# A change to a kernel

A Trainium2 kernel in raw Bass. Each change is traced through the code before it is run; then its result is given, and at the end why.

## The inputs

From the reference program:

~~~python
kernel_name = 'mk_adj_ffn_d1_adj_r2_87bd6e'
~~~

The reference program's inputs, by name, type and shape:

~~~text
x: float32 [4096, 512]
adj: float32 [4096, 4096]
L0_gnn_W_q: float32 [512, 512]
L0_gnn_b_q: float32 [512]
L0_gnn_W_k: float32 [512, 512]
L0_gnn_b_k: float32 [512]
L0_gnn_W_v: float32 [512, 512]
L0_gnn_b_v: float32 [512]
L0_ffn_routing_token: float32 [512]
L0_ffn_gamma_light: float32 [512]
L0_ffn_w1_light: float32 [512, 256]
L0_ffn_b1_light: float32 [256]
L0_ffn_w2_light: float32 [256, 512]
L0_ffn_b2_light: float32 [512]
L0_ffn_gamma_heavy: float32 [512]
L0_ffn_w1_heavy: float32 [512, 2048]
L0_ffn_b1_heavy: float32 [2048]
L0_ffn_w2_heavy: float32 [2048, 512]
L0_ffn_b2_heavy: float32 [512]
~~~

## The kernel

This version passes the check below. Parts that the changes do not touch are left out, as marked.

~~~python
from contextlib import ExitStack
import numpy as np
import concourse.bass as bass
from concourse import mybir
ALU = mybir.AluOpType
ACT = mybir.ActivationFunctionType
AX_X = mybir.AxisListType.X
F32 = mybir.dt.float32
F16 = mybir.dt.float16
I32 = mybir.dt.int32
U32 = mybir.dt.uint32
P = 128
# ... lines 13 to 32 left out
HALF = NT // 2
# ... lines 34 to 39 left out
TILES = [b for g in MEMBERS for b in g] + [HALF + b for g in reversed(MEMBERS) for b in g]
K_OF = [TILE_K[b % HALF] for b in TILES]
# ... lines 42 to 68 left out
        if K_OF[u] > FIRST:
            chain.step(last)
            chain.step(dve.match_replace(keep["spare"][:, :], top_keys[:, u, 0:FIRST], rk[:, TILES[u], 0:KEYS], 0.0))
            last = dve.max(top_keys[:, u, FIRST:MOST], keep["spare"][:, :])
    chain.step(last)
    chain.step(dve.tensor_scalar(keep["valid"][:, mine, :], top_keys[:, mine, :], 0.0, None, ALU.is_gt))
    return dve.tensor_scalar(keep["idx"][:, mine, :], top_keys[:, mine, :], -1.0, 0.0, ALU.add, ALU.max)
def count_classes(dve, chain, w, h):
    mine = slice(h * HALF, (h + 1) * HALF)
    chain.step(dve.tensor_scalar(w["dcap"][:, :], w["deg"][:, mine], float(CLASSES - 1), None, ALU.min))
    return dve.tensor_tensor(w["hot"][:, :, :], w["dcap"][:, :].unsqueeze(1).broadcast_to([P, CLASSES, HALF]),
                             w["class_f"][:, :].unsqueeze(2).broadcast_to([P, CLASSES, HALF]), ALU.is_equal)
def prefix_classes(pe, keep, ps, h):
    flat = keep["ranking"]["hot"][:, :, :].rearrange("p c i -> p (c i)")
    pe.matmul(ps[:, 0, :], keep["before"][:, :], flat, start=True, stop=True)
    return pe.matmul(ps[:, 1, :], keep["ones16"][:, :], flat, start=True, stop=True)
def rank_tokens(dve, chain, w, ps, h):
    mine = slice(h * HALF, (h + 1) * HALF)
    run, spots, rank_f, rank_i = w["run"], w["spots"], w["rank_f"], w["rank_i"]
    chain.step(dve.tensor_tensor_scan(run[:, 1:], w["ones256"][:, :], ps[:, 1, :], 0.0, ALU.mult, ALU.add))
    chain.step(dve.tensor_tensor(spots[:, :], run[:, 0:2 * P], ps[:, 0, :], ALU.add))
    chain.step(dve.tensor_tensor(spots[:, :], spots[:, :], w["hot"][:, :, :].rearrange("p c i -> p (c i)"), ALU.mult))
    chain.step(dve.tensor_reduce(rank_f[:, mine], spots[:, :].rearrange("p (c i) -> p i c", c=CLASSES), AX_X, ALU.add))
    chain.step(dve.tensor_copy(rank_i[:, mine], rank_f[:, mine]))
    dve.tensor_scalar(w["row_f"][:, :], rank_f[:, mine], float(HALF), float(h * HALF * P), ALU.mult, ALU.add)
    chain.step(dve.tensor_single_scalar(w["rank_tile"][:, :], rank_i[:, mine], 7, ALU.logical_shift_right))
    chain.step(dve.tensor_tensor(w["beyond"][:, h], run[:, HALF:HALF * CLASSES:HALF], w["caps"][:, :], ALU.is_gt))
    return dve.scalar_tensor_tensor(rank_i[:, mine], w["rank_tile"][:, :], float(1 - HALF * P), w["row_f"][:, :], ALU.mult, ALU.add)
def scatter_record(pool, w, ranktab, t):
    return pool.indirect_dma_start(out=ranktab, out_offset=bass.IndirectOffsetOnAxis(ap=w["rank_i"][:, t:t + 1], axis=0),
                                   in_=w["rec"][:, t, :], in_offset=None)
def gnn_ffn_kernel(nc, x, adj, wq, bq, wk, bk, wv_t, bv, rtok, gl, w1l, b1l, w2l, b2l,
                   gh, w1h, b1h, w2h, b2h, out):
    qytab = nc.dram_tensor("qytab", (N, 2 * D), F32).ap()
    qtab, ytab = qytab[:, 0:D], qytab[:, D:2 * D]
    qcopy = nc.dram_tensor("qcopy", (N, D), F32).ap()
    ranktab = nc.dram_tensor("ranktab", (N, REC), F32).ap()
    nattab = nc.dram_tensor("nattab", (N, 2), F32).ap()
    x1tab = nc.dram_tensor("x1tab", (N, D), F32).ap()
    y2ttab = nc.dram_tensor("y2ttab", (NT, P, KC * 2 * P), F16).ap()
    with ExitStack() as ctx:
        def sb(name, shape, dt, c=ctx):
            return c.enter_context(nc.sbuf_tensor(name, shape, dt))
        keep = {
            "wv": sb("wv", [P, KC, 2, D], F16), "bvw": sb("bvw", [P, D], F16), "b2w": sb("b2w", [P, D], F16), "ym": sb("ym", [32, D], F16),
            "ident": sb("ident", [P, P], F32), "ident16": sb("ident16", [P, P], F16),
            "zeros": sb("zeros", [P, D], F16), "ones16": sb("ones16", [P, P], F16), "c64": sb("c64", [P, P], F16),
            "ones": sb("ones_f", [P, P], F32), "before": sb("before", [P, P], F16),
            "shares": sb("shares", [P, NT, 2], F32), "tok": sb("tok", [P, NT], I32), "cs": sb("cs", [P, NT], F32),
            "overflow": sb("overflow", [P, 1], I32), "token_no": sb("token_no", [P, NT], I32),
            "w1l": sb("w1l_hl", [P, 2, KC, HL], F16), "w2l": sb("w2l_hl", [P, 2, HL // P, D], F16),
            "b1l": sb("b1l_sb", [P, HL // P], F32), "b1h": sb("b1h_sb", [P, HH // P], F32),
            "gain_h": sb("gain_h", [P, KC], F32),
        }
        keep["s"] = keep["shares"][:, :, 0]
        sem = Semaphores(nc)
        with ExitStack() as listing:
            def rows(name, shape, dt):
                return sb(name, shape, dt, listing)
            lists = {
                **keep,
                "rk": rows("rk", [P, NT, REC], F32), "top_keys": rows("top_keys", [P, NT, MOST], F32), "spare": rows("spare", [P, KEYS], F32),
                "idx": rows("idx", [P, NT, MOST], I32), "valid": rows("valid", [P, NT, MOST], F32),
                "ranking": {
                    "rec": rows("rec", [P, NT, REC], F32), "deg": rows("deg", [P, NT], F32), "listed": rows("listed", [P, NG], F32),
                    "class_f": rows("class_f", [P, CLASSES], F32), "caps": rows("caps", [P, CLASSES - 1], F32),
                    "dcap": rows("dcap", [P, HALF], F32), "hot": rows("hot", [P, CLASSES, HALF], F16),
                    "run": rows("run", [P, 2 * P + 1], F32), "spots": rows("spots", [P, 2 * P], F32), "ones256": rows("ones256", [P, 2 * P], F32),
                    "rank_f": rows("rank_f", [P, NT], F32), "rank_i": rows("rank_i", [P, NT], I32),
                    "row_f": rows("row_f", [P, HALF], F32), "rank_tile": rows("rank_tile", [P, HALF], I32),
                    "beyond": rows("beyond", [P, 2, CLASSES - 1], F32), "facts": rows("over_facts", [P, 4], F32), "over": rows("over", [P, 2], F32),
                },
            }
            scan_and_project(nc, lists, x, adj, wq, bq, wk, bk, wv_t, bv, gl, w1l, w2l, gh, b1l, b2l, b1h,
                             ytab, qtab, ranktab, sem)
            sem.done()
            attend_listed(nc, lists, rtok, qytab, ranktab, nattab, x1tab, y2ttab, sem)
        sem.done()
        overflow = nc.values_load(keep["overflow"][0:1, 0:1], min_val=0, max_val=P)
        with nc.If(overflow > 0):
# ... lines 149 to 160 stand in the diff
def scan_and_project(nc, keep, x, adj, wq, bq, wk, bk, wv_t, bv, gl, w1l, w2l, gh, b1l, b2l, b1h,
                     ytab, qtab, ranktab, sem):
    with ExitStack() as ctx:
        def sb(name, shape, dt):
            return ctx.enter_context(nc.sbuf_tensor(name, shape, dt))
        def pb(name, shape, dt):
            return ctx.enter_context(nc.psum_tensor(name, shape, dt))
        def sems(*names):
            return [sem(n) for n in names]
        adj_sb = sb("adj_sb", [P, ADJ, SEGS, SEG + FIRST], F32)
        xg = sb("xg", [P, 2, GROUP, D], F32)
        wq_sb, wk_sb = (sb(n, [P, KC, D], F32) for n in ("wq_sb", "wk_sb"))
        wv_sb, w1l_raw, w2l_raw = wq_sb, wk_sb[:, 0:2, :].rearrange("p a (b n) -> p (a b) n", n=HL), wk_sb[:, 2:4, :]
        bq_sb, bk_sb, gl_sb, gh_sb, gain_l, u32 = (sb(n, [P, KC], F32) for n in ("bq_sb", "bk_sb", "gl_sb", "gh_sb", "gain_l", "u32"))
        bq_wide = sb("bq_wide", [P, KC, P], F32)
        bv_sb, b2_sb, half_row = sb("bv_sb", [P, D], F32), sb("b2_sb", [P, D], F32), sb("half_row", [P, 3, D], F16)
        m32 = sb("m32", [P, 2, D], F32)
        m_hl, u_hl = sb("m_hl", [P, KC, 2, D], F16), sb("u_hl", [P, KC, 2], F16)
        wrow, c_ms = sb("wrow", [P, D], F16), sb("c_ms", [P, P], F16)
        c0 = sb("c0", [P, 1], F32)
        w = keep["ranking"]
        rec, deg, listed = w["rec"], w["deg"], w["listed"]
        ones8, half_pow = sb("ones8", [P, FIRST], F32), sb("half_pow", [P, 1], F32)
        jbase_i, jbase = sb("jbase_i", [P, KEYS], I32), sb("jbase", [P, KEYS], F32)
        class_i, third = sb("class_i", [P, CLASSES], I32), sb("third", [P, 1], F32)
        part_i, hi_mask, lo_mask = sb("part_i", [P, 1], I32), sb("hi_mask", [P, 1], F32), sb("lo_mask", [P, 1], F32)
        stats, mv = sb("stats", [P, 2, GROUP, 6], F32), sb("mv", [P, 2, GROUP, 2], F32)
        var_eps, rstd = sb("var_eps", [P, 2, GROUP], F32), sb("rstd", [P, 2, GROUP], F32)
        y32 = sb("y32", [P, 4, D], F32)
        y_rows = sb("y_rows", [P, 3, 2, D], F16)
        y_t = sb("y_t", [P, 3, 2, KC, P], F16)
        q32 = sb("q32", [P, 4, D], F32)
        c_part = sb("c_part", [P, 2, GROUP], F32)
        counted_junk = sb("counted_junk", [P, N], F16)
        raw = sb("raw", [P, 2, GROUP, KEYS], U32)
        spot = sb("spot", [P, GROUP, KEYS], F32)
        ym_hi, ym_lo, ym_part = (sb(n, [32, D], F16) for n in ("ym_hi", "ym_lo", "ym_part"))
        ps_q = [pb(f"ps_q{i}", [P, D], F32) for i in range(2)]
        ps_t = [pb(f"ps_t{i}", [P, 2 * KC, P], F16) for i in range(2)]
        ps_v = pb("ps_v", [P, 16 + 2 * GROUP], F32)
        ps_c = [pb("ps_c", [P, GROUP, 2], F32), ps_v[:, 16:].rearrange("p (s e) -> p s e", s=GROUP)]
        ps_y = pb("ps_y", [P, D], F32)
        ps_r = pb("ps_r", [P, 2, 2 * P], F32)
        qk_in, bqk_in, gains_in, bv_in, wv_in, light_in, biases_in = sems(
            "qk_in", "bqk_in", "gains_in", "bv_in", "wv_in", "light_in", "biases_in")
        x_in, adj_in = [sem("x_in0"), sem("x_in1")], [sem(f"adj_in{r}") for r in range(ADJ)]
        y_out, q_out = [sem(f"y_out{r}") for r in range(4)], [sem(f"q_out{r}") for r in range(4)]
        rank_out, rk_in = sem("rank_out0"), sem("rk_in0")
        pool0, consts, dve0, act0 = sems("pool0", "consts", "dve0", "act0")
        bq_ready, m_done, m_copied, m_ready, vec_done, w_done, w_high, rows_ready, u_ready = sems(
            "bq_ready", "m_done", "m_copied", "m_ready", "vec_done", "w_done", "w_high", "rows_ready", "u_ready")
        split_high, split_low = sems("split_high", "split_low")
        scanned, entries_counted, keyed = sems("scanned", "entries_counted", "keyed")
        var_ready, rstd_ready, y_ready, rows_high, rows_low, rows_used = sems(
            "var_ready", "rstd_ready", "y_ready", "rows_high", "rows_low", "rows_used")
        t_full, t_left, q_full, q_left, c_full, c_read = sems("t_full", "t_left", "q_full", "q_left", "c_full", "c_read")
        class_ready, prefixed, ranked = sems("class_ready", "prefixed", "ranked")
        summed, mean_high, noted, mean_rows, idx_ready, prep = sems("summed", "mean_high", "noted", "mean_rows", "idx_ready0", "prep0")
        x_groups = x.rearrange("(g s p) d -> g p s d", s=GROUP, p=P)
        adj_tiles = adj.rearrange("(t p) (r j) -> t p r j", p=P, r=SEGS)
        rank_halves = ranktab.rearrange("(h p b) n -> h p (b n)", h=2, p=P)
        y_tiles, q_tiles = ytab.rearrange("(t p) d -> t p d", p=P), qtab.rearrange("(t p) d -> t p d", p=P)
        with nc.Block() as block:
            @block.sync
            def _(sp):
                def load_x(g):
                    wait(sp, y_ready, GROUP * (g - 1))
                    sp.dma_start(xg[:, g % 2], x_groups[g]).then_inc(x_in[g % 2], 16)
                def load_adj(t):
                    wait(sp, scanned, t - ADJ + 1)
                    wait(sp, entries_counted, t - ADJ + 1)
                    sp.dma_start(adj_sb[:, t % ADJ, :, 0:SEG], adj_tiles[t]).then_inc(adj_in[t % ADJ], 16)
                def store_y(t):
                    sp.wait_ge(y_ready, t + 1)
                    sp.dma_start(y_tiles[t], y32[:, t % 4]).then_inc(y_out[t % 4], 16)
                def store_q(t):
                    sp.wait_ge(q_left, t + 1)
                    sp.dma_start(q_tiles[t], q32[:, t % 4]).then_inc(q_out[t % 4], 16)
                sp.dma_start(wk_sb[:, :, :], wk.rearrange("(c p) k -> p c k", p=P)).then_inc(qk_in, 16)
                sp.dma_start(wq_sb[:, :, :], wq.rearrange("(c p) k -> p c k", p=P)).then_inc(qk_in, 16)
# ... lines 241 to 253 left out
                for step in range(STEPS):
# ... lines 255 to 264 left out
                            sp.dma_start(t[:, :], s.rearrange("(c p) -> p c", p=P),
                                         allow_slow_non_contiguous=True).then_inc(biases_in, 16)
                    for t in x_at(step):
                        store_y(t)
                        if t % GROUP == GROUP - 1 and t // GROUP + 2 < NG:
                            load_x(t // GROUP + 2)
                    for t in x_at(step - 3):
                        store_q(t)
                    if step == RECORDS0_STEP:
                        sp.wait_ge(rank_out, 16 * HALF)
                        sp.dma_start(keep["rk"][:, 0:HALF, :].rearrange("p b n -> p (b n)"), rank_halves[0]).then_inc(rk_in, 16)
                for t in x_at(STEPS - 3) + x_at(STEPS - 2) + x_at(STEPS - 1):
                    store_q(t)
                sp.wait_ge(biases_in, 32)
                for r in range(4):
                    sp.wait_ge(y_out[r], 16 * NT // 4)
                    sp.wait_ge(q_out[r], 16 * NT // 4)
            @block.gpsimd
            def _(pool):
                ch = Chain(pool, pool0)
                pool.memset(adj_sb[:, :, :, SEG:SEG + FIRST], 1.0).then_inc(consts, 1)
                pool.memset(ones8[:, :], 1.0).then_inc(consts, 1)
                ch.step(pool.memset(keep["ident"][:, :], 0.0))
                ch.step(pool.affine_select(out=keep["ident"][:, :], in_=keep["ident"][:, :], compare_op=ALU.not_equal,
                                           fill=1.0, base=0, pattern=[[-1, P]], channel_multiplier=1))
                pool.tensor_copy(keep["ident16"][:, :], keep["ident"][:, :])
                pool.memset(keep["ones16"][:, :], 1.0)
                pool.memset(keep["c64"][:, :], YS)
                pool.memset(c_ms[:, :], MS)
                pool.memset(wrow[:, :], 0.0)
                pool.memset(keep["bvw"][:, :], 0.0)
                pool.memset(keep["b2w"][:, :], 0.0)
                pool.memset(half_pow[:, :], -0.5)
                pool.memset(keep["zeros"][:, :], 0.0).then_inc(consts, 1)
                pool.memset(keep["ones"][:, :], 1.0)
                pool.memset(w["ones256"][:, :], 1.0)
                pool.iota(jbase_i[:, :], pattern=[[2 * SEG, SEGS], [0, FIRST]], base=2, channel_multiplier=0)
                pool.iota(class_i[:, :], pattern=[[-1, CLASSES]], base=CLASSES - 1, channel_multiplier=0)
                pool.iota(part_i[:, :], pattern=[[0, 1]], base=0, channel_multiplier=1)
                pool.iota(keep["token_no"][:, :], pattern=[[P, NT]], base=0, channel_multiplier=1)
                for c in range(CLASSES - 1):
                    pool.memset(w["caps"][:, c:c + 1], float(room(CLASSES - 1 - c)))
                ch.step(pool.memset(keep["before"][:, :], 1.0))
                pool.affine_select(out=keep["before"][:, :], in_=keep["before"][:, :], compare_op=ALU.is_gt, fill=0.0, base=0,
                                   pattern=[[1, P]], channel_multiplier=-1).then_inc(consts, 1)
                def powers(g):
                    pool.wait_ge(var_ready, g + 1)
                    pool.tensor_tensor(rstd[:, g % 2], var_eps[:, g % 2], half_pow[:, :].broadcast_to([P, GROUP]),
                                       ALU.pow).then_inc(rstd_ready, 1)
                def normalise(t):
                    g, s = t // GROUP, t % GROUP
                    if s == 0:
                        powers(g)
                        pool.wait_ge(rstd_ready, g + 1)
                    wait(pool, y_out[t % 4], 16 * (t // 4))
                    wait(pool, rows_high, t - 3)
                    wait(pool, rows_low, t - 3)
                    pool.tensor_scalar(y32[:, t % 4], xg[:, g % 2, s], mv[:, g % 2, s, 0:1], rstd[:, g % 2, s:s + 1],
                                       ALU.subtract, ALU.mult).then_inc(y_ready, 1)
                def low_rows(t):
                    pool.wait_ge(rows_high, t + 1)
                    pool.tensor_tensor(y_rows[:, t % 3, 1, :], y32[:, t % 4], y_rows[:, t % 3, 0, :],
                                       ALU.subtract).then_inc(rows_low, 1)
                def low_wv():
                    pool.wait_ge(split_high, 1)
                    pool.tensor_tensor(keep["wv"][:, :, 1, :], wv_sb[:, :, :], keep["wv"][:, :, 0, :], ALU.subtract).then_inc(split_low, 1)
                def low_light():
                    pool.wait_ge(split_high, 2)
                    pool.tensor_tensor(keep["w1l"][:, 1], w1l_raw[:, :, :], keep["w1l"][:, 0], ALU.subtract).then_inc(split_low, 1)
                    pool.wait_ge(split_high, 3)
                    pool.tensor_tensor(keep["w2l"][:, 1], w2l_raw[:, :, :], keep["w2l"][:, 0], ALU.subtract).then_inc(split_low, 1)
                def scatter(t):
                    if t == 0:
                        pool.wait_ge(ranked, 1)
                        pool.wait_ge(keyed, HALF // GROUP)
                        pool.wait_ge(c_read, HALF // GROUP)
                        pool.wait_ge(noted, 1)
                    scatter_record(pool, w, ranktab, t).then_inc(rank_out, 16)
                normalise(0)
                for t in range(NT):
# ... lines 345 to 358 stand in the diff
                ch = Chain(dve, dve0)
                def statistics(g):
                    dve.wait_ge(x_in[g % 2], 16 * (g // 2 + 1))
                    wait(dve, y_ready, GROUP * (g - 1))
                    for s in range(GROUP):
                        last = dve.bn_stats(stats[:, g % 2, s], xg[:, g % 2, s])
                    ch.step(last)
                    for s in range(GROUP):
                        last = dve.bn_aggr(mv[:, g % 2, s], stats[:, g % 2, s])
                    ch.step(last)
                    dve.tensor_scalar(var_eps[:, g % 2], mv[:, g % 2, :, 1], EPS_LN, 1.0 / (YS * YS), ALU.add,
                                      ALU.mult).then_inc(var_ready, 1)
                def undo(g):
                    mine = slice(g * GROUP, (g + 1) * GROUP)
                    dve.wait_ge(rstd_ready, g + 1)
                    dve.tensor_copy(rec[:, mine, MEAN], mv[:, g % 2, :, 0])
                    dve.reciprocal(rec[:, mine, SIGMA], rstd[:, g % 2])
                def scan(t):
                    dve.wait_ge(adj_in[t % ADJ], 16 * (t // ADJ + 1))
                    for r in range(SEGS):
                        last = dve.max_index(raw[:, t // GROUP % 2, t % GROUP, r * FIRST:(r + 1) * FIRST], ones8[:, :],
                                             adj_sb[:, t % ADJ, r, :])
                    last.then_inc(scanned, 1)
                def keys(g):
                    dve.wait_ge(scanned, GROUP * (g + 1))
                    ch.step(dve.scalar_tensor_tensor(spot[:, :, :], raw[:, g % 2], 2.0, jbase[:, :].unsqueeze(1).broadcast_to([P, GROUP, KEYS]),
                                                     ALU.mult, ALU.add))
                    mine = rec[:, g * GROUP:(g + 1) * GROUP, 0:KEYS]
                    dve.scalar_tensor_tensor(mine, raw[:, g % 2], float(SEG), spot[:, :, :], ALU.is_lt, ALU.mult).then_inc(keyed, 1)
                    dve.wait_ge(keyed, g + 1)
                    ch.step(dve.tensor_scalar(spot[:, :, :], mine, 0.0, None, ALU.is_gt, ALU.add, accum_out=listed[:, g:g + 1]))
                def low_m(kc):
                    dve.wait_ge(m_copied, 2 * kc + 2)
                    dve.tensor_tensor(m_hl[:, kc, 1, :], m32[:, kc % 2, :], m_hl[:, kc, 0, :], ALU.subtract).then_inc(m_ready, 1)
                def vectors():
                    dve.wait_ge(vec_done, 1)
                    dve.tensor_scalar(c0[:, :], ps_v[:, 8:9], ZS, None, ALU.mult)
                    ch.step(dve.tensor_scalar(u32[:, :], ps_v[:, 0:4], MS, None, ALU.mult))
                    ch.step(dve.tensor_copy(u_hl[:, :, 0], u32[:, :]))
                    dve.tensor_tensor(u_hl[:, :, 1], u32[:, :], u_hl[:, :, 0], ALU.subtract).then_inc(u_ready, 1)
                    dve.wait_ge(w_high, 2)
                    dve.scalar_tensor_tensor(wrow[32:33, :], ps_r[32:33, :, :].rearrange("p a b -> p (a b)"), YS, half_row[32:33, 0, :],
                                             ALU.mult, ALU.subtract).then_inc(rows_ready, 1)
                def shift(g):
                    dve.wait_ge(c_full, g + 1)
                    ch.step(dve.tensor_scalar(c_part[:, g % 2], ps_c[g % 2][:, :, 0], ZS / (YS * MS), c0[:, 0:1], ALU.mult, ALU.add))
                    dve.scalar_tensor_tensor(rec[:, g * GROUP:(g + 1) * GROUP, SHIFT], ps_c[g % 2][:, :, 1], ZS / (YS * MS),
                                             c_part[:, g % 2], ALU.mult, ALU.add).then_inc(c_read, 1)
                dve.wait_ge(consts, 4)
                dve.tensor_copy(jbase[:, :], jbase_i[:, :])
                dve.tensor_copy(w["class_f"][:, :], class_i[:, :])
                dve.tensor_copy(rec[:, :, TOKEN], keep["token_no"][:, :]).then_inc(noted, 1)
                dve.tensor_copy(keep["shares"][:, :, 1], keep["token_no"][:, :])
                dve.tensor_scalar(hi_mask[:, :], part_i[:, :], 0.0, None, ALU.is_equal)
                dve.tensor_scalar(lo_mask[:, :], part_i[:, :], 1.0, None, ALU.is_equal)
                dve.memset(w["run"][:, 0:1], 0.0)
                dve.memset(keep["top_keys"][:, :, :], 0.0)
                ch.step(dve.tensor_scalar(third[:, :], part_i[:, :], 2.0, None, ALU.is_equal))
                ch.step(dve.tensor_tensor(hi_mask[:, :], hi_mask[:, :], third[:, :], ALU.add))
                for step in range(STEPS):
                    if step < NT:
                        scan(step)
                    if step == 0:
                        dve.wait_ge(bqk_in, 32)
                        dve.tensor_copy(bq_wide[:, :, :], bq_sb[:, :].unsqueeze(2).broadcast_to([P, KC, P])).then_inc(bq_ready, 1)
                        statistics(0)
                        low_m(0)
                        low_m(1)
                    if step == 1:
                        low_m(2)
                        low_m(3)
                    if step == 2:
                        vectors()
                    if step == 3:
                        dve.wait_ge(gains_in, 32)
                        dve.tensor_scalar(keep["gain_h"][:, :], gh_sb[:, :], YS, None, ALU.mult)
                        dve.tensor_scalar(gain_l[:, :], gl_sb[:, :], YS, None, ALU.mult).then_inc(u_ready, 1)
                        dve.wait_ge(w_high, 6)
                        dve.scalar_tensor_tensor(keep["bvw"][32:33, :], bv_sb[32:33, :], YS, half_row[32:33, 1, :],
                                                 ALU.mult, ALU.subtract).then_inc(rows_ready, 1)
# ... lines 439 to 442 left out
                    for t in x_at(step + 2):
                        if t % GROUP == 0 and t > 0:
                            statistics(t // GROUP)
                    for t in x_at(step):
                        if t % GROUP == GROUP - 1:
                            undo(t // GROUP)
                    for t in x_at(step - 3):
                        if t % GROUP == GROUP - 1:
                            shift(t // GROUP)
                    if step == RANK0_STEP:
                        dve.wait_ge(entries_counted, HALF)
                        count_classes(dve, ch, w, 0).then_inc(class_ready, 1)
                    if step == RANK0_STEP + 2:
                        dve.wait_ge(prefixed, 1)
                        rank_tokens(dve, ch, w, ps_r, 0).then_inc(ranked, 1)
                dve.wait_ge(rk_in, 16)
                dve.tensor_copy(keep["tok"][:, 0:HALF], keep["rk"][:, 0:HALF, TOKEN])
                for g in range(NG // 2):
                    choose_rows(dve, ch, keep, g).then_inc(idx_ready, 1)
                dve.wait_ge(mean_high, 1)
                ch.step(dve.scalar_tensor_tensor(ym_lo[:, :], ps_y[0:32, :], 1.0 / N, ym_hi[:, :], ALU.mult, ALU.subtract))
                ch.step(dve.tensor_scalar(ym_part[:, :], ym_hi[:, :], hi_mask[0:32, :], None, ALU.mult))
                dve.scalar_tensor_tensor(keep["ym"][:, :], ym_lo[:, :], lo_mask[0:32, :], ym_part[:, :], ALU.mult, ALU.add)
                for t in x_at(STEPS - 3) + x_at(STEPS - 2) + x_at(STEPS - 1):
                    if t % GROUP == GROUP - 1:
                        shift(t // GROUP)
                dve.wait_ge(c_read, NG)
                dve.tensor_copy(keep["cs"][:, :], rec[:, :, SHIFT])
            @block.scalar
            def _(act):
                ch = Chain(act, act0)
                def leave_m(kc):
                    act.wait_ge(m_done, kc + 1)
                    wait(act, m_ready, kc - 1)
                    act.activation(m32[:, kc % 2, :], ps_q[kc % 2][:, :], ACT.Copy, scale=MS).then_inc(m_copied, 1)
                    act.wait_ge(m_copied, 2 * kc + 1)
                    act.activation(m_hl[:, kc, 0, :], m32[:, kc % 2, :], ACT.Copy).then_inc(m_copied, 1)
                def count(t):
                    act.wait_ge(adj_in[t % ADJ], 16 * (t // ADJ + 1))
                    wait(act, entries_counted, t)
                    act.activation(counted_junk[:, :].rearrange("p (r j) -> p r j", r=SEGS), adj_sb[:, t % ADJ, :, 0:SEG].bitcast(U32),
                                   ACT.Sign, accum_out=deg[:, t:t + 1]).then_inc(entries_counted, 1)
                def high_rows(t):
                    act.wait_ge(y_ready, t + 1)
                    wait(act, rows_used, t - 2)
                    act.activation(y_rows[:, t % 3, 0, :], y32[:, t % 4], ACT.Copy).then_inc(rows_high, 1)
                def leave_turned(t):
                    act.wait_ge(t_full, t + 1)
                    wait(act, q_full, t - 2)
                    act.activation(y_t[:, t % 3].rearrange("p e k t -> p (e k t)"), ps_t[t % 2][:, :, :].rearrange("p m t -> p (m t)"),
                                   ACT.Copy).then_inc(t_left, 1)
                def leave_q(t):
                    act.wait_ge(q_full, t + 1)
                    wait(act, q_out[t % 4], 16 * (t // 4))
                    act.activation(q32[:, t % 4], ps_q[t % 2][:, :], ACT.Copy, scale=1.0 / MS).then_inc(q_left, 1)
                def high_bias_rows():
                    act.wait_ge(w_done, 1)
                    act.wait_ge(consts, 4)
                    w = ps_r[:, :, :].rearrange("p a b -> p (a b)")
                    act.activation(wrow[0:1, :], w[0:1, :], ACT.Copy, scale=YS).then_inc(w_high, 1)
                    act.activation(half_row[32:33, 0, :], w[32:33, :], ACT.Copy, scale=YS).then_inc(w_high, 1)
                    act.wait_ge(bv_in, 64)
                    act.activation(keep["bvw"][0:1, :], bv_sb[0:1, :], ACT.Copy, scale=YS).then_inc(w_high, 1)
                    act.activation(half_row[32:33, 1, :], bv_sb[32:33, :], ACT.Copy, scale=YS).then_inc(w_high, 1)
                    act.activation(keep["b2w"][0:1, :], b2_sb[0:1, :], ACT.Copy, scale=YS).then_inc(w_high, 1)
                    act.activation(half_row[32:33, 2, :], b2_sb[32:33, :], ACT.Copy, scale=YS).then_inc(w_high, 1)
                def split_wv():
                    act.wait_ge(wv_in, 16)
                    ch.step(act.activation(wv_sb[:, :, :], wv_sb[:, :, :], ACT.Copy, scale=YS))
                    act.activation(keep["wv"][:, :, 0, :], wv_sb[:, :, :], ACT.Copy).then_inc(split_high, 1)
                def split_light():
                    act.wait_ge(light_in, 32)
                    act.wait_ge(u_ready, 2)
                    for kc in range(KC):
                        last = act.activation(w1l_raw[:, kc, :], w1l_raw[:, kc, :], ACT.Copy, scale=gain_l[:, kc:kc + 1])
                    ch.step(last)
                    act.activation(keep["w1l"][:, 0], w1l_raw[:, :, :], ACT.Copy).then_inc(split_high, 1)
                    ch.step(act.activation(w2l_raw[:, :, :], w2l_raw[:, :, :], ACT.Copy, scale=YS))
                    act.activation(keep["w2l"][:, 0], w2l_raw[:, :, :], ACT.Copy).then_inc(split_high, 1)
                for step in range(STEPS):
                    for t in x_at(step):
                        high_rows(t)
                    if step < NT:
                        count(step)
                    if step == 0:
                        leave_m(0)
                        leave_m(1)
                    if step == 1:
                        leave_m(2)
# ... lines 532 to 545 stand in the diff
                    leave_q(t)
            @block.tensor
            def _(pe):
                pe.wait_ge(qk_in, 32)
                for kc in range(KC):
                    if kc >= 2:
                        pe.wait_ge(m_copied, 2 * (kc - 1))
                    for d in range(KC):
                        last = pe.matmul(ps_q[kc % 2][:, :], wq_sb[:, d, kc * P:(kc + 1) * P], wk_sb[:, d, :],
                                         start=(d == 0), stop=(d == KC - 1))
                    last.then_inc(m_done, 1)
                pe.wait_ge(bqk_in, 32)
                pe.wait_ge(bq_ready, 1)
                for kc in range(KC):
                    for d in range(KC):
                        pe.matmul(ps_v[:, kc:kc + 1], wq_sb[:, d, kc * P:(kc + 1) * P], bk_sb[:, d:d + 1],
                                  start=(d == 0), stop=(d == KC - 1))
                for d in range(KC):
                    last = pe.matmul(ps_v[:, 8:9], bq_wide[:, d, :], bk_sb[:, d:d + 1], start=(d == 0), stop=(d == KC - 1))
                last.then_inc(vec_done, 1)
                for d in range(KC):
                    last = pe.matmul(ps_r[:, :, :].rearrange("p a b -> p (a b)"), bq_wide[:, d, :], wk_sb[:, d, :],
                                     start=(d == 0), stop=(d == KC - 1))
                last.then_inc(w_done, 1)
                pe.wait_ge(consts, 4)
                pe.matmul(ps_y[:, :], keep["ones16"][:, :], keep["zeros"][:, :], start=True, stop=False, skip_group_check=True)
                def turn(t):
                    pe.wait_ge(rows_low, t + 1)
                    pe.wait_ge(rows_high, t + 1)
                    wait(pe, t_left, t - 1)
                    for m in range(2 * KC):
                        last = pe.transpose(ps_t[t % 2][:, m, :], y_rows[:, t % 3, m // KC, m % KC * P:(m % KC + 1) * P], keep["ident16"][:, :])
                    last.then_inc(t_full, 1)
                    for e in range(2):
                        last = pe.matmul(ps_y[:, :], keep["ones16"][:, :], y_rows[:, t % 3, e, :], start=False, stop=False,
                                         skip_group_check=True)
                    last.then_inc(rows_used, 1)
                def queries(t):
                    g, s = t // GROUP, t % GROUP
                    if t == 0:
                        pe.wait_ge(m_ready, KC)
                        pe.wait_ge(u_ready, 1)
                        pe.wait_ge(rows_ready, 1)
                        pe.wait_ge(w_high, 1)
                    pe.wait_ge(t_left, t + 1)
                    wait(pe, q_left, t - 1)
                    if s == 0:
                        wait(pe, c_read, g - 1)
                    for c in range(KC):
                        for e, f in PASSES:
                            pe.matmul(ps_q[t % 2][:, :], y_t[:, t % 3, e, c, :], m_hl[:, c, f, :],
                                      start=(c == 0 and e + f == 0), stop=False, skip_group_check=True)
                        pe.matmul(ps_c[g % 2][:, s, :], y_t[:, t % 3, 0, c, :], u_hl[:, c, :], start=(c == 0), stop=False,
                                  skip_group_check=True)
                        last = pe.matmul(ps_c[g % 2][:, s, 0:1], y_t[:, t % 3, 1, c, :], u_hl[:, c, 0:1], start=False,
                                         stop=(c == KC - 1), skip_group_check=True)
                    if s == GROUP - 1:
                        last.then_inc(c_full, 1)
                    pe.matmul(ps_q[t % 2][:, :], c_ms[:, :], wrow[:, :], start=False, stop=True, skip_group_check=True).then_inc(q_full, 1)
                def sum_up():
                    pe.matmul(ps_y[:, 0:1], keep["ones16"][:, :], keep["zeros"][:, 0:1], start=False, stop=True,
                              skip_group_check=True).then_inc(summed, 1)
                for step in range(STEPS):
                    for t in x_at(step):
                        turn(t)
                    for t in x_at(step - 1):
                        queries(t)
                    if step == RANK0_STEP + 1:
                        pe.wait_ge(class_ready, 1)
                        prefix_classes(pe, keep, ps_r, 0).then_inc(prefixed, 1)
                    if step == X_STEP[NT - 1]:
                        sum_up()
                for t in x_at(STEPS - 1):
                    queries(t)
RING = 41
QR, XR, X1R, QP = 5, 5, 5, 8
DIAGS = 19
JUNK = 2
LEAD = 4
OWN, MIX, TURN_MIX, VALUES, NORM, TURN_Y2, LEAVE_Y2 = 2, 4, 5, 6, 10, 11, 11
# ... lines 626 to 643 left out
def attend_listed(nc, keep, rtok, qytab, ranktab, nattab, x1tab, y2ttab, sem):
# ... lines 645 to 647 left out
    with ExitStack() as ctx:
# ... lines 649 to 697 left out
        with nc.Block() as block:
            @block.sync
            def _(sp):
# ... lines 701 to 707 left out
                sp.wait_ge(rank_out, 16 * HALF)
                sp.dma_start(rk[:, HALF:NT, :].rearrange("p b n -> p (b n)"), rank_halves[1]).then_inc(rk_in, 16)
# ... lines 710 to 719 left out
            def _(pool):
# ... lines 721 to 740 left out
                for u in range(NT):
                    gather(u)
                    if u >= FIRST_SCATTER:
                        for t in range(SCATTERED * (u - FIRST_SCATTER), min(HALF, SCATTERED * (u - FIRST_SCATTER + 1))):
                            if t == 0:
                                pool.wait_ge(ranked, 1)
                            scatter_record(pool, w, ranktab, HALF + t).then_inc(rank_out, 16)
# ... lines 748 to 884 left out
            def _(dve):
                soften, preps, normed = Chain(dve, soft), Chain(dve, prep), Chain(dve, norm)
                def choose(g):
                    if g == NG // 2:
                        dve.wait_ge(rk_in, 16)
                        dve.tensor_copy(keep["tok"][:, HALF:NT], rk[:, HALF:NT, TOKEN])
# ... lines 891 to 1305 left out
        before = sb("before_f", [P, P], F32)
# ... lines 1307 to 1817 left out
~~~

## The check

Each version is built for the chip and then run in the instruction-level simulator with its race detector on. The run must end, and the outputs must be finite and agree with the reference within bounds. A version can fail by a data race, a semaphore race, a deadlock, NaN or inf, wrong values, a read of memory that it has not written, or a refusal by the build. The simulator fills memory that was never written with NaN and refuses most reads of bytes that still belong to an earlier tile.

## Change 1, to the kernel above

~~~diff
--- before.py
+++ after.py
@@ -149,12 +149,10 @@
             attend_all(nc, keep, x, adj, rtok, ytab, qtab, qcopy, nattab, x1tab, y2ttab, sem)
         feed_forward(nc, keep, y2ttab, x1tab, nattab, w1h, w2h, b2h, out, sem)
 ADJ = 4
-FIRST_X, X_STEPS = 4, 27
+FIRST_X, X_STEPS = 4, 19
 X_STEP = [FIRST_X + t * X_STEPS // NT for t in range(NT)]
 STEPS = NT + 3
 RANK0_STEP = HALF + 1
-SCATTER0_STEP = X_STEP[HALF - 1] + 4
-PER_SCATTER = 3
 RECORDS0_STEP = NT - 2
 def x_at(step):
     return [t for t in range(NT) if X_STEP[t] == step]
@@ -345,14 +343,10 @@
                     if t + 1 < NT:
                         normalise(t + 1)
                     low_rows(t)
-                    if t == 10:
-                        low_wv()
-                    if t == 12:
-                        low_light()
-                    n = PER_SCATTER * (X_STEP[t] - SCATTER0_STEP)
-                    if X_STEP[t] != X_STEP[t - 1] and 0 <= n < HALF:
-                        for m in range(n, min(HALF, n + PER_SCATTER)):
-                            scatter(m)
+                low_wv()
+                low_light()
+                for m in range(HALF):
+                    scatter(m)
                 pool.wait_ge(rank_out, 16 * HALF)
             @block.vector
             def _(dve):
@@ -532,14 +526,14 @@
                         leave_m(3)
                     if step == 2:
                         high_bias_rows()
+                    for t in x_at(step - 2):
+                        leave_q(t)
                     for t in x_at(step):
                         leave_turned(t)
-                    if step == 10:
+                    if step == 26:
                         split_wv()
-                    if step == 11:
+                    if step == 28:
                         split_light()
-                    for t in x_at(step - 2):
-                        leave_q(t)
                 act.wait_ge(summed, 1)
                 act.activation(ym_hi[:, :], ps_y[0:32, :], ACT.Copy, scale=1.0 / N).then_inc(mean_high, 1)
                 for t in x_at(STEPS - 2) + x_at(STEPS - 1):
~~~

### Trace

1. The hunks in order.
 - Constants: `X_STEPS` 27 → 19, which moves `X_STEP` and so `x_at` on sync, DVE, ACT and PE; `SCATTER0_STEP` and `PER_SCATTER` go.
 - Pool: `low_wv` at t = 10, `low_light` at t = 12 and the staged scatters move after the tile loop. This touches `split_high`, `split_low`, `rank_out`, `rec`, `ranktab`.
 - ACT: `leave_q` for `x_at(step - 2)` now precedes `leave_turned`; `split_wv` and `split_light` go from steps 10 and 11 to 26 and 28. This touches `q32`, `y_t`, `t_left`, `q_left`, `split_high`.

2. Constants. The lines defining `NT` and `GROUP` are left out. `run`, `spots` and `ps_r` hold 2·P = 256 columns of CLASSES·HALF, and 4 + 27 = 31 fits NT = 32, HALF = 16, STEPS = 35; GROUP = 4 is taken as the working value. New `X_STEP`: t = 0,1 → 4; 2,3 → 5; 4,5 → 6; 6 → 7; 7,8 → 8; 9,10 → 9; 11 → 10; 12,13 → 11; 14,15 → 12; 16 → 13; 17,18 → 14; 19,20 → 15; 21 → 16; 22,23 → 17; 24,25 → 18; 26 → 19; 27,28 → 20; 29,30 → 21; 31 → 22. Every tile is drawn once. Several consecutive steps now hold pairs, so the rings must be retraced.

3. PE against ACT with pairs. Let step s hold a, a+1, step s−1 hold a−2, a−1 and step s−2 hold a−4, a−3. PE runs turn(a), turn(a+1), queries(a−2), queries(a−1). ACT runs high_rows for both, count(s), leave_q(a−4), leave_q(a−3), leave_turned(a), leave_turned(a+1). Does this close a cycle? `wait(act, q_full, t - 2)` in leave_turned(a+1) needs queries(a−2). That needs `wait(pe, q_left, t - 1)` = a−3, met by leave_q(a−4), which now stands earlier in ACT's step. leave_q(a−3) needs `q_full` a−2, that is queries(a−3), in PE step s−1. With the old order leave_q(a−4) stood behind leave_turned(a+1), and that would have been a cycle; the swap removes it.

4. First trips. Step 4: turn(0), turn(1) need no `t_left`; leave_turned(0), (1) follow. Step 5: turn(3) needs `t_left` 2, which has arrived. queries(0) needs `t_left` 1 and no `q_left`; leave_turned(3) needs `q_full` 1, met by queries(0). Step 6: leave_q(0), leave_q(1) need `q_full` 2, from PE step 5; leave_turned(5) needs `q_full` 3, queries(2) in PE step 6, which needs `q_left` 1, just given. Single steps such as 7 only loosen this.

5. Rows. high_rows(a+1) needs `rows_used` a−1, i.e. turn(a−2), in PE step s−1. turn(a+1) needs low_rows(a+1), which Pool issues after normalise(a+2). That needs `y_out` of tile a−2 (sync step s−1 or earlier), `rows_high` a−1 and, at a group start, `var_ready` from statistics issued at X_STEP − 2 = s−1. All precede. `y_rows` slots stay guarded: high_rows(t+3) waits for turn(t), which waited for `rows_low` t+1.

6. Statistics against x loads. `load_x(g)` is issued after store_y(4g−5); statistics(g) is at X_STEP[4g] − 2. Values (load, statistics): g = 2: 5, 6; g = 3: 8, 9; g = 4: 10, 11; g = 5: 12, 13; g = 6: 15, 16; g = 7: 17, 18. The load is always one step ahead. Could sync be stuck first? `load_adj` waits for `scanned` t−3 and `entries_counted` t−3; its call sites are left out, but four slots bound any lead at ADJ, so at sync step k it needs at most scan(k) and count(k). count(k) follows high_rows of x_at(k), whose store_y(t−4) lies at least two steps back. No cycle.

7. Reuse of `mv` and `rstd`. statistics(g+2) overwrites the slot read by undo(g). undo(g) is at X_STEP[4g+3], statistics(g+2) one step later on the same engine, and its `wait(dve, y_ready, GROUP * (g - 1))` covers Pool's normalise reads. powers(g+2) writes `rstd` only after `var_ready` g+3, incremented after undo(g) in DVE's strict FIFO and behind `ch.step` waits. Closed.

8. Shifts and `ps_c`. queries(4h) waits for `c_read` h−1, shift(h−2), at DVE step X_STEP[4h−5] + 3 = X_STEP[4h]; PE runs queries(4h) one step later. Checks: queries(20) at 16, shift(3) at 15; queries(24) at 19, shift(4) at 18; queries(28) at 21, shift(5) at 20. shift(g) needs `c_full` from PE step X_STEP + 1, two steps earlier. The skill's PSUM page has two engines on one bank and quadrant collide; `ps_c` alternates banks and the waits keep PE off the bank being read.

9. Output slots. leave_q(t) at X_STEP[t] + 2 waits for store_q(t−4) at sync step X_STEP[t−4] + 3. X_STEP[t] − X_STEP[t−4] is at least 2, so that sync step is no later than X_STEP[t] + 1. Closed.

10. Ranking. count_classes at DVE step 17 needs `entries_counted` 16; prefix_classes at PE step 18; rank_tokens at DVE 19. `ps_r` has no other use by then. `sum_up` fires at step X_STEP[31] = 22, after turn(31) in that same step. Tails: x_at(32) to x_at(34) are empty; the last leave_q is at 24, the last store_q and shift at 25, so nothing is lost.

11. Pool's tail. low_wv waits for `split_high` 1 (ACT step 26), low_light for 2 and 3 (step 28). Both steps are below 35, so they run. The loads into `wv_sb` and `w1l_raw` stand among left-out sync lines, but their waits `wv_in` and `light_in` are unchanged and ACT only reads later. No other printed wait uses `split_high` or `split_low` in this block.

12. Does sync deadlock at `RECORDS0_STEP` = 30, where `sp.wait_ge(rank_out, 16 * HALF)` holds the queue until all 16 scatters land? Pool reaches scatter after ACT step 28. ACT step 28 needs adjacency tile 28, issued by sync before step 30, and `u_ready` 2 from DVE step 3. leave_q and leave_turned have no tiles there. Pool's own loop ends after rows_high(31) at ACT step 22 and store_y(27) at sync step 20. So the scatters do not depend on sync beyond step 30; no cycle.

13. Scatter contents. Sixteen calls give 16·16 = 256, matching both waits; waiting for the full total avoids the skill's DMA warning about several transfers sharing one semaphore. The t = 0 waits on `ranked`, `keyed`, `c_read` and `noted` remain. `rec` columns for tiles 0 to 15 are complete: undo(3) at 12, shift(3) at 15. Later DVE writes go to other tiles' columns. `rank_i[:, 0:HALF]` is not rewritten here.

14. The removed names `SCATTER0_STEP` and `PER_SCATTER` have no other printed use; later scatters use `SCATTERED` and `FIRST_SCATTER`. No buffer grows.

15. Weighing. The riskiest change is the denser pairing, where leave_turned(a+1) waits on queries(a−2); the moved `leave_q` line closes it. Second is the late scatter against sync's step-30 wait, closed by ACT's step 28 not depending on it. What remains open is only the left-out sync lines and GROUP. The forecast is a pass.

Verdict before the run: it passes the check (chance of passing: 88 in 100).

### Result

The version passed the check.

## Why change 1 passed

A near version deadlocked:

~~~text
DeadlockException: Deadlock detected!
simulate(): machine quiescent with 51 timeline(s) still parked — deadlock:
  core 0 I-107: parked on SemWait { wait: SyncWait { sync_type: semaphore, id: 139, ant_name: Some("entries_counted"), wait_mode: sem_ge_imm, wait_value: Some(8), wait_reg: None }, receive_overhead_ns: 0 }
  core 0 I-1174: parked on SemWait { wait: SyncWait { sync_type: semaphore, id: 149, ant_name: Some("q_full"), wait_mode: sem_ge_imm, wait_value: Some(3), wait_reg: None }, receive_overhead_ns: 8 }
[cut]
~~~

From that version to this one:

~~~diff
--- before.py
+++ after.py
@@ -344,8 +344,6 @@
                         normalise(t + 1)
                     low_rows(t)
-                    if t == 10:
-                        low_wv()
-                    if t == 12:
-                        low_light()
+                low_wv()
+                low_light()
                 for m in range(HALF):
                     scatter(m)
@@ -529,12 +527,12 @@
                     if step == 2:
                         high_bias_rows()
+                    for t in x_at(step - 2):
+                        leave_q(t)
                     for t in x_at(step):
                         leave_turned(t)
-                    if step == 10:
+                    if step == 26:
                         split_wv()
-                    if step == 11:
+                    if step == 28:
                         split_light()
-                    for t in x_at(step - 2):
-                        leave_q(t)
                 act.wait_ge(summed, 1)
                 act.activation(ym_hi[:, :], ps_y[0:32, :], ACT.Copy, scale=1.0 / N).then_inc(mean_high, 1)
~~~

The tightest place is ACT's order when successive steps carry two tiles each. With `X_STEPS` at 19, tiles 0 and 1 fall on step 4, 2 and 3 on step 5, 4 and 5 on step 6. At step 6, `leave_turned(5)` runs `wait(act, q_full, t - 2)`, which needs 3, so it needs `queries(2)`. On PE `queries(2)` runs `wait(pe, q_left, t - 1)`, which needs 1, so it needs `leave_q(0)`, which ACT also issues at step 6. This version puts the `leave_q` loop before the `leave_turned` loop, so the increment comes first.

In the near version `leave_q` stands last in the step, and the circle closes: ACT waits for PE, PE for ACT. The message shows a wait on `q_full` at 3 and one on `entries_counted` at 8. `leave_q(2)` also waits for 3, but only at step 7, after `count(7)` would have brought `entries_counted` to 8. So I-1174 is likely `leave_turned(5)`; I-107 is likely sync's `load_adj(11)`, parked as a consequence.

The original order survived with `X_STEPS` at 27 because tile 5 then sits on step 8 and tile 2 on step 5, so `queries(2)` comes at PE step 6. The deciding rule comes from the code: an in-order queue must issue an increment before a wait that depends on it.

On a chip. No chip run of this version is shown, and a pass in the simulator leaves that open.

The trace in hindsight. The forecast was right. Steps 3 and 4 decided it: step 3 names the cycle of the old order, and step 4 gives the very trip, `leave_turned(5)` on `q_full` 3 and `queries(2)` on `q_left` 1, that the near run stopped at. The `X_STEP` list, the load and statistics pairs of step 6, the shift steps of step 8 and the 256 of step 13 recount as written. Steps 6, 11 and 12 rested partly on left-out sync lines, and `GROUP` = 4 was a working value. The pass settles the open doubt about the sync lines as far as deadlock in this simulated run goes.

To carry over. When a schedule is compressed so that consecutive steps each carry two tiles, trace the second tile's wait through the other engine and back, and check that the increment it finally needs is issued earlier on the waiting engine's own queue.
